# A change to a kernel

A Trainium2 kernel in raw Bass. Each change is traced through the code before it is run; then its result is given, and at the end why.

## The inputs

From the reference program:

~~~python
kernel_name = 'mk_flamingo_gated_d1_seqx_r4_6d0349'
~~~

The reference program's inputs, by name, type and shape:

~~~text
x: float32 [4, 512, 256]
ctx_1024: float32 [4, 1024, 256]
g_xattn: float32 [1]
g_ffn: float32 [1]
L0_xattn_Wq: float32 [256, 256]
L0_xattn_bq: float32 [256]
L0_xattn_Wk: float32 [256, 256]
L0_xattn_bk: float32 [256]
L0_xattn_Wv: float32 [256, 256]
L0_xattn_bv: float32 [256]
L0_xattn_Wo: float32 [256, 256]
L0_xattn_bo: float32 [256]
L0_ffn_gate_w: float32 [256, 8]
L0_ffn_gate_b: float32 [8]
L0_ffn_sw1: float32 [1, 256, 512]
L0_ffn_sb1: float32 [1, 512]
L0_ffn_sw2: float32 [1, 256, 256]
L0_ffn_sb2: float32 [1, 256]
L0_ffn_rw1: float32 [8, 256, 512]
L0_ffn_rb1: float32 [8, 512]
L0_ffn_rw2: float32 [8, 256, 256]
L0_ffn_rb2: float32 [8, 256]
~~~

## The kernel

This version passes the check below. Parts that the changes do not touch are left out, as marked.

~~~python
import math
from contextlib import ExitStack
import concourse.bass as bass
from concourse import mybir
F32 = mybir.dt.float32
F32R = mybir.dt.float32r
BF16 = mybir.dt.bfloat16
I32 = mybir.dt.int32
U32 = mybir.dt.uint32
ALU = mybir.AluOpType
ACT = mybir.ActivationFunctionType
X_AXIS = mybir.AxisListType.X
P = 128
NB, NQ, NK, D = 4, 512, 1024, 256
NH, DH = 16, 16
DT = D // P
QT = NQ // P
# ... lines 18 to 25 left out
NE = 9
NR = NE - 1
FF = 256
EARLY = 2
LATE = NE - EARLY
# ... lines 31 to 33 left out
REGION = NQ * NB + P
SPARES = NR - 1
SLOTS = NR * REGION + SPARES * P
TILES_R = NB * NQ * 2 // P + NR - 1
TAB = 40
ZG = 11
# ... lines 40 to 43 left out
BLK = 512
EPS = 1e-5
SCALE = 1.0 / DH ** 0.5
def build(nc, x, ctx_in, gates, wqkv, bqkv, wo, bo, gate_w, gate_b, wexp, b1, b2, ident, tri, out):
    dram = lambda name, shape, dt: nc.dram_tensor(name, shape, dt, kind="Internal").ap()
    q_parts = dram("q_parts", [NB, 3, D, NQ], BF16)
# ... lines 50 to 53 left out
    acc = dram("acc", [NB * NQ + (1 + SPARES) * P, D], F32)
    w_parts = dram("w_parts", [LATE, P, 2 * WCOLS], F32)
    b1_parts = dram("b1_parts", [3, NE * 4 * P], BF16)
    b2_parts = dram("b2_parts", [3, NE * D], BF16)
    with ExitStack() as es:
        sb = lambda name, shape, dt=F32, st=es: st.enter_context(nc.sbuf_tensor(name, shape, dt))
        ps = lambda name, shape, st=es: st.enter_context(nc.psum_tensor(name, shape, F32))
        sem = lambda name: es.enter_context(nc.semaphore(name))
# ... lines 62 to 66 left out
        zg = sb("zg", [P, ZG, ROW])
        sb("rest", [P, 2 * WCOLS - ZG * ROW])
        W0 = nc.sbuf_base
        sP = ExitStack()
        b2_r = sb("b2_r", [NE, D], F32, sP)
        b1_t = sb("b1_t", [NE * 4, P], F32, sP)
        b2_p = sb("b2_p", [NE, 3, D], BF16, sP)
        b1_p = sb("b1_p", [NE * 4, 3, P], BF16, sP)
        sP.close()
        sb("early_weights", [P, EARLY, WU, UNIT], F32R)
        strip = nc.alloc_sbuf_tensor_at("strip", [MROWS - SROWS, HG, NQ], BF16, offset=W0 + 8192)
# ... lines 78 to 88 left out
        b1_s = sb("b1_s", [P, NE, 4])
# ... lines 90 to 103 left out
        z_names = [("a_in", [P, QT, D], F32), ("zT0", [P, 2, DT, BLK], F32R), ("wo_s", [P, DT, D], F32),
                   ("aT", [P, DT, BLK], F32), ("zT1", [P, 2, DT, BLK], F32R), ("zT2", [P, 2, DT, BLK], F32R),
# ... lines 106 to 109 left out
                   ("slot_f", [P, 2 * QT], F32), ("slot_u", [P, NB, 2 * QT], U32), ("nt2", [P, 2, QT], F32),
                   ("tok", [P, NB * QT], U32), ("spare", [P, 1 + SPARES], U32)]
# ... lines 112 to 114 left out
        brow1 = sb("brow1", [P, NE, 2 * D], BF16, sZ)
        brow2 = sb("brow2", [P, NE, D], BF16, sZ)
        sZ.close()
        a_in, zT0, wo_s, aT, zT1, zT2, zx012, pt, small, cmp, rank, chosen, before, held, uone, slf, slot_f, slot_u, nt2, tok, spare = (
            sb(*a) for a in z_names)
        def lT(b):
            return a_in[0:NR, 0:2].rearrange("e t d -> e (t d)") if b < 3 else cmp[0:NR].rearrange("e a r n -> e (a r n)")
# ... lines 122 to 125 left out
        b_names = [("pr", [P, 4, HG, NQ], F32), ("vt", [P, NG, KT, HG * VW], F32), ("osb", [P, NQ], F32),
                   ("rden", [P, QT * HG], F32), ("ast", [P, 2, QT, HG * DH], F32)]
        pr, vt, osb, rden, ast = (sb(*b, sB) for b in b_names)
        a_last = vt[:, 0].rearrange("p k c -> p (k c)").rearrange("p (t d) -> p t d", d=D)
        over = sum(nbytes(a, t) for _, a, t in a_names) - sum(nbytes(a, t) for _, a, t in z_names + b_names)
# ... lines 131 to 147 left out
        fill = zg[:, ZG - 1]
        spare_ids = zg[:, ZG - 2, 0:SPARES * 8].rearrange("p (k c) -> p k c", c=8)
# ... lines 150 to 154 left out
        ids = sb("ids", [P, TAB], U32)
        LU = -(-(nc.sbuf_base - W0) // (4 * UNIT))
        wall = nc.alloc_sbuf_tensor_at("wall", [P, LU + LATE * WU, UNIT], F32R, offset=W0)
        kq_at = W0 + (LU + (LATE - NG) * WU) * 4 * UNIT
        assert kq_at >= B_END
        kq = nc.alloc_sbuf_tensor_at("kq", [MROWS, NG, HG * (NK + NQ)], BF16, offset=kq_at)
# ... lines 161 to 169 left out
        psS = ps("psS", [P, 2, NQ], pb)
        psO = ps("psO", [P, 2, NQ], pb)
        pb.close()
        psX = ps("psX", [P, 2, BLK])
        psH = ps("psH", [P, 2, 2, BLK])
        psY = ps("psY", [P, 2, BLK])
        psE = psO[:].rearrange("p a t -> p (a t)")
        psL = psO[:, 0]
        psZ, psR, psG, psQ = psX, psH[:, 0], psH[:, 1], psY
# ... lines 179 to 204 left out
        a_ld = sem("a_in"); at_full = sem("at_full"); at_ok = sem("at_ok")
        tail_c = sem("tail_in"); bo_in = sem("bo_in"); b_in = sem("bias_in"); bt_full = sem("bias_turned"); bt_ok = sem("bias_turn_copied"); bp_ok = sem("bias_parts"); bp_c = sem("bias_chain"); io_c = sem("index_chain"); bp_st = sem("bias_stored")
        xb_ok = sem("x_biased"); u_ok = sem("prefix_ok")
        wo_full = sem("wo_full"); wo_taken = sem("wo_taken"); zn_ok = sem("zn_ok"); zt_full = sem("zt_full")
        zt_hi = sem("zt_hi"); zt_ok = sem("zt_ok"); rch = sem("router_chain")
        lg_full = sem("lg_full"); lg_sb = sem("lg_sb"); lt_full = sem("lt_full")
# ... lines 211 to 217 stand in the diff
        wp_hi = sem("staged_hi"); wp_ok = sem("staged_lo"); wp_st = sem("staged_stored"); wl_ld = sem("late_weights_in")
        zg_ld = [sem(f"tile_in{s}") for s in range(ZG)]
        zz_full = sem("tile_turned"); zz_hi = sem("tile_hi"); zz_ok = sem("tile_ok")
        rh_full = sem("tile_h"); rs_ok = sem("tile_silu"); rg_ok = sem("tile_gated")
        rt_full = sem("tile_g_turned"); rt_hi = sem("tile_g_hi"); rt_ok = sem("tile_g_ok")
        id_ok = sem("tile_ids"); ry_full = sem("tile_y"); ry_ok = sem("tile_y_ok"); added = sem("tile_added"); issued = sem("tile_add_issued"); out_st = sem("out_stored")
        def w_at(e):
            return LU + WU * e if e < LATE else WU * (e - LATE)
        def raw_of(e):
            return (e + 1) % NE
# ... lines 228 to 233 left out
        def psB(b):
            return psX if b in (1, 2) else psY
# ... lines 236 to 263 left out
        def score_bank(s, j):
            if isinstance(s, int) and s >= TAIL and j >= 2:
                return psM[:, 1, (j - 2) * NQ:(j - 1) * NQ]
# ... lines 267 to 279 left out
        def _(sp):
# ... lines 281 to 296 left out
            def stores(b, load_next, beside=None):
# ... lines 298 to 302 left out
                for c in range(3):
# ... lines 304 to 311 left out
                    for m in range(DT):
                        sp.wait_ge(k_ok, 2 + 6 * b + 2 * c + m + 1)
                        dst = q_parts[b] if c == 2 else k_parts[b, :, :, c * BLK:(c + 1) * BLK]
                        sp.dma_start(dst[:, m * P:(m + 1) * P, :].rearrange("s p t -> p s t"),
# ... lines 316 to 389 left out
            sp.dma_start(a_in[:], attn[0]).then_inc(a_ld, 16)
            def load_output(b):
                sp.wait_ge(at_full, b)
                sp.dma_start(a_in[:], attn[b]).then_inc(a_ld, 16)
            sp.wait_ge(wp_st, 32 * LATE)
            for u in range(NG):
# ... lines 396 to 398 left out
                if u:
                    sp.wait_ge(s_full, HG * KT * (UNITS - NG + u))
                    late_weights(LATE - NG + u - 1, u - 1)
# ... lines 402 to 404 left out
            late_weights(LATE - 1, NG - 1)
            sp.wait_ge(pv_done, 4 + KT * UNITS)
            sp.wait_ge(bp_st, 16 * 6)
            sp.wait_ge(b2_ok, 1)
            sp.dma_start(b2_sh[0:3], b2_parts[:, NR * D:NE * D]).then_inc(b2_in, 16)
# ... lines 410 to 412 left out
            for e in range(1, LATE - NG):
                late_weights(e, NG + e)
            sp.wait_ge(fill_ok, 2)
            spare_rows = zs[NR * REGION:SLOTS].rearrange("(k p) c -> p k c", p=P)
            sp.dma_start(spare_rows[:, :, 0:264], fill[:, 0:264].unsqueeze(1).to_broadcast([P, SPARES, 264])).then_inc(fill_st, 16)
            sp.dma_start(spare_rows[:, :, 264:272], spare_ids).then_inc(fill_st, 16)
            def store_base(b):
                sp.wait_ge(y_taken, b + 1)
                sp.dma_start(acc[b * NQ:(b + 1) * NQ].rearrange("(t p) d -> p t d", p=P),
                             xs[:, b * QT:(b + 1) * QT]).then_inc(base_st, 16)
            sp.wait_ge(tab_ok, 1)
            for e in range(0, NR, 4):
# ... lines 425 to 431 stand in the diff
            sp.dma_start(brow2[0:3], b2_parts.rearrange("s (e c) -> s e c", e=NE)).then_inc(brow_ld, 16)
            store_base(1)
            sp.wait_ge(sc_last, 16 * 2 * QT)
            sp.wait_ge(fill_st, 16 * (2 + NR))
            sp.wait_ge(tab_ok, 2)
            sp.wait_ge(added, 16)
            def load_tile(i):
                if i >= ZG:
                    sp.wait_ge(ry_ok, i - ZG + 1)
                    sp.wait_ge(id_ok, i - ZG + 1)
                row, = table(mybir.EngineType.SP, T_ROW + i, 1, SLOTS - P)
                sp.dma_start(zg[:, i % ZG], zs[bass.ds(row, P)]).then_inc(zg_ld[i % ZG], 16)
            for i in range(4):
                load_tile(i)
# ... lines 446 to 451 stand in the diff
                sp.dma_start(out[b].rearrange("(p r) d -> p (r d)", p=P),
                             acc[b * NQ:(b + 1) * NQ].rearrange("(p r) d -> p (r d)", p=P)).then_inc(out_st, 16)
            sp.wait_ge(out_st, 16 * NB)
        @block.gpsimd
        def _(pool):
# ... lines 457 to 472 left out
            def split_max(n, parity):
                pool.wait_ge(mt_copied, n + 1)
                nc.gpsimd.tensor_tensor(msb[:, parity, 0], mcp[:], none[:].to_broadcast([HG * QT, P]), ALU.subtract).then_inc(m_chain, 1)
# ... lines 476 to 478 left out
                nc.gpsimd.tensor_tensor(msb[:, parity, 1], mcp[:], none[:].to_broadcast([HG * QT, P]), ALU.subtract).then_inc(m_chain, 1)
# ... lines 480 to 489 left out
            nc.gpsimd.dma_start(wraw[:, 0], wexp[raw_of(NE - 1)]).then_inc(raw_ld[0], 16)
            nc.gpsimd.dma_start(wraw[:, 1], wexp[raw_of(NE - 2)]).then_inc(raw_ld[1], 16)
# ... lines 492 to 511 left out
            nc.gpsimd.iota(tok[:], pattern=[[P, NB * QT]], base=0, channel_multiplier=1).then_inc(io_c, 1)
            nc.gpsimd.iota(spare[:], pattern=[[P, 1 + SPARES]], base=NB * NQ, channel_multiplier=1).then_inc(io_c, 1)
            nc.gpsimd.iota(i_raw[:, 0:NR], pattern=[[REGION // P, NR]], base=0, channel_multiplier=0).then_inc(io_c, 1)
            nc.gpsimd.iota(i_raw[:, NR:NR + P], pattern=[[1, P]], base=0, channel_multiplier=-1).then_inc(io_c, 1)
# ... lines 516 to 521 left out
            nc.gpsimd.tensor_tensor(bo_s, bo_s, tg[:, 0:1].to_broadcast([P, D]), ALU.mult).then_inc(u_ok, 1)
            pool.wait_ge(u_ok, 4)
            def bias_x(b):
                rows = xs[:, b * QT:(b + 1) * QT]
                nc.gpsimd.tensor_tensor(rows, rows, bo_s.unsqueeze(1).to_broadcast([P, QT, D]),
# ... lines 527 to 534 left out
            def stage(e):
                pool.wait_ge(raw_ld[0], 16 * (2 + e))
                nc.gpsimd.tensor_copy(wraw[:, 1].bitcast(F32R), wraw[:, 0]).then_inc(wp_hi, 1)
                pool.wait_ge(wp_hi, e + 1)
                nc.gpsimd.tensor_tensor(wraw[:, 0].bitcast(F32R), wraw[:, 0], wraw[:, 1], ALU.subtract).then_inc(wp_ok, 1)
                pool.wait_ge(wp_ok, e + 1)
                nc.gpsimd.dma_start(w_parts[e, :, 0:WCOLS], wraw[:, 1]).then_inc(wp_st, 16)
                nc.gpsimd.dma_start(w_parts[e, :, WCOLS:2 * WCOLS], wraw[:, 0]).then_inc(wp_st, 16)
# ... lines 543 to 548 stand in the diff
                if 3 <= n < 2 + LATE:
                    raw_in(n - 2)
                split_max(n + 1, (n + 1) % 2)
                if n < EARLY:
                    pool.wait_ge(raw_ld[n], 16)
                    prepare(n, NE - 1 - n, n)
                    if n == 1:
# ... lines 556 to 561 stand in the diff
                for k in range(2):
                    for t in range(QT):
                        nc.gpsimd.indirect_dma_start(
                            out=zs[:, :],
                            out_offset=bass.IndirectOffsetOnAxis(ap=slot_u[:, b, k * QT + t:k * QT + t + 1], axis=0),
                            in_=zx(b)[:, t], in_offset=None, bounds_check=SLOTS - 1).then_inc(sc_done if b < NB - 1 else sc_last, 16)
            pool.wait_ge(pv_done, 4 + KT * UNITS)
# ... lines 569 to 582 stand in the diff
            nc.gpsimd.iota(row_i[:, 64:64 + LAST_DRAIN + DRAIN], pattern=[[DRAIN, LAST_DRAIN // DRAIN + 1], [0, DRAIN]], base=0, channel_multiplier=0).then_inc(io_c, 1)
            nc.gpsimd.iota(row_i[:, 64 + LAST_DRAIN + DRAIN:], pattern=[[0, TAB + 2 - LAST_DRAIN - DRAIN]], base=LAST_DRAIN, channel_multiplier=0).then_inc(io_c, 1)
            pool.wait_ge(io_c, 9)
# ... lines 586 to 595 stand in the diff
                if i % 4 == 0:
                    waits = add_waits(mybir.EngineType.Pool, T_WAIT + i, 4)
                pool.wait_ge(ry_ok, i + 1)
                pool.wait_ge(id_ok, i + 1)
                if i % DRAIN == 0 and i <= LAST_DRAIN:
                    pool.wait_ge(added, 16 * (i + 1))
                else:
                    pool.wait_ge(added, waits[i % 4])
                nc.gpsimd.indirect_dma_start(
                    out=acc[:, :], out_offset=bass.IndirectOffsetOnAxis(ap=ids[:, i:i + 1], axis=0),
                    in_=ysb[:, i % YB], in_offset=None, bounds_check=NB * NQ + (1 + SPARES) * P - 1, compute_op=ALU.add,
                    engine_sem=issued).then_inc(added, 16)
        @block.scalar
        def _(act):
# ... lines 610 to 625 left out
            def biased(b, c):
                for m in range(DT):
                    act.wait_ge(f_full, 6 + 6 * b + 2 * c + m + 1)
                    act.wait_ge(qk_st[c], 32 * (b + 1))
                    nc.scalar.activation(parts[:, c, m, 0], psF[:, m], ACT.Identity,
# ... lines 631 to 691 left out
                        if k == KT - 1 and j == 1:
                            act.wait_ge(pv_done, 4 + KT * (n + 1))
                            nc.scalar.copy(osb[:], psO[:, u % 2]).then_inc(o_copied, 1)
                    for f, b_r in beside_attention.get(router_stage(u, k, last), ()):
                        f(b_r)
# ... lines 697 to 703 stand in the diff
                for k in range(DT):
                    nc.scalar.copy(zT(b)[:, 0, k], psX[:, k]).then_inc(zt_hi, 1)
            def r_logits(b):
                act.wait_ge(lg_full, b + 1)
                act.wait_ge(at_full, max(b + 1, 3))
                if b == 3:
                    act.wait_ge(cw_ok, b)
                nc.scalar.activation(lT(b), (psL if b < 3 else psX[:, 0])[0:NR], ACT.Identity, bias=gb_s[:, 0:1]).then_inc(lg_sb, 1)
            def r_exp(b):
                act.wait_ge(d_ok, b + 1)
# ... lines 714 to 720 stand in the diff
            for u in range(NG):
                unit_exps(NB - 1, u, True)
            def silu(b, j):
                act.wait_ge(h_full, 2 * b + j + 1)
                if b:
                    act.wait_ge(gl_ok, 2 * b - 1 + j)
                nc.scalar.activation(g[:, j], psH[:, j, 0], ACT.Silu, bias=b1_s[:, 0, j:j + 1]).then_inc(sil_ok, 1)
            def gated_high(b, j):
                if b > 1:
                    act.wait_ge(w2_done, b - 1)
                elif b:
# ... lines 732 to 752 stand in the diff
            silu(3, 0)
            silu(3, 1)
            gated_high(3, 0)
            gated_high(3, 1)
# ... lines 757 to 770 left out
            def tile_out(i):
                e, = table(mybir.EngineType.Activation, T_E + i, 1, NE - 1)
# ... lines 773 to 775 left out
                nc.scalar.activation(ysb[:, i % YB], psQ[:, i % 2, 0:D], ACT.Identity,
                                     scale=zg[:, i % ZG, bass.ds(e + D, 1)]).then_inc(ry_ok, 1)
# ... lines 778 to 790 left out
        def _(dve):
# ... lines 792 to 796 left out
            def variances(rows, base):
# ... lines 798 to 800 left out
                chain(last, base + 1)
# ... lines 802 to 804 left out
                chain(last, base + 2)
                V.tensor_scalar(veps[:], mv[:, :, 1], EPS, None, ALU.add).then_inc(var_ok, 1)
            def normalise(rows, dst, done, nth, base):
                dve.wait_ge(std_ok, nth)
                chain(V.reciprocal(rstd[:], std[:]), base + 1)
                chain(V.tensor_tensor(nt[:], rstd[:], rstd[:], ALU.mult), base + 2)
                chain(V.tensor_tensor(nt[:], nt[:], veps[:], ALU.mult), base + 3)
                chain(V.tensor_scalar(nt[:], nt[:], -0.5, 1.5, ALU.mult, ALU.add), base + 4)
                chain(V.tensor_tensor(rstd[:], rstd[:], nt[:], ALU.mult), base + 5)
                for t in range(QT):
                    last = V.tensor_scalar(dst[:, t], rows(t), mv[:, t, 0:1], rstd[:, t:t + 1],
# ... lines 816 to 856 left out
            A_LINKS = 2 + 5
            def phase_a(b, last):
                base = b * A_LINKS + 7
# ... lines 860 to 862 left out
                if not last:
                    dve.wait_ge(x_in, 16 * (NB - 1))
                    variances(x_rows(b + 1), base)
                    residues(b, 1)
                    low(b + 1, 0)
                    normalise(x_rows(b + 1), zA, z_ok, b + 2, base + 2)
# ... lines 869 to 876 left out
            V.tensor_copy(b1_t[:], psO[0:NE * 4, 0, 0:P]).then_inc(bt_ok, 1)
# ... lines 878 to 892 left out
            def unit(b, u, last):
# ... lines 894 to 905 left out
                if last:
                    V.tensor_tensor(a_last[:, :, u * HG * DH:(u + 1) * HG * DH].rearrange("p t (h d) -> p t h d", d=DH),
                                    psO[:, u % 2].rearrange("p (t h v) -> p t h v", h=HG, v=VW)[:, :, :, 0:DH],
                                    rden[:].rearrange("p (t h) -> p t h", h=HG).unsqueeze(3).to_broadcast([P, QT, HG, DH]),
# ... lines 910 to 912 left out
                V.tensor_tensor(ast[:, u % 2].rearrange("p t (h d) -> p (t h) d", d=DH), o[:, :, 0:DH],
                                rden[:].unsqueeze(2).to_broadcast([P, QT * HG, DH]), ALU.mult).then_inc(o_taken, 1)
# ... lines 915 to 919 left out
            def r_sum(b):
                rows = xs[:, b * QT:(b + 1) * QT]
                dve.wait_ge(wo_full, b + 1)
                dve.wait_ge(xb_ok, b + 1)
                V.scalar_tensor_tensor(out=rows, in0=(psX if b < 3 else psY)[:].rearrange("p a (t d) -> p (a t) d", d=D), scalar=tg[:, 0:1],
                                       in1=rows, op0=ALU.mult, op1=ALU.add).then_inc(wo_taken, 1)
                dve.wait_ge(wo_taken, b + 1)
                for t in range(QT):
                    last = V.bn_stats(stats[:, t], xs[:, b * QT + t])
                link(last)
                for t in range(QT):
                    last = V.bn_aggr(mv[:, t], stats[:, t])
                link(last)
            def r_scale(b):
                link(V.tensor_scalar(veps[:], mv[:, :, 1], EPS, None, ALU.add))
                link(V.tensor_scalar(nt[:].bitcast(I32), veps[:].bitcast(I32), 1, None, ALU.logical_shift_right))
                link(V.tensor_scalar(rstd[:].bitcast(I32), nt[:].bitcast(I32), -1.0, 1597463007.0, ALU.mult, ALU.add))
                for _ in range(3):
                    link(V.scalar_tensor_tensor(out=nt2[:, 0], in0=rstd[:], scalar=-0.5, in1=rstd[:], op0=ALU.mult, op1=ALU.mult))
                    link(V.tensor_tensor(nt2[:, 1], nt2[:, 0], veps[:], ALU.mult))
                    link(V.scalar_tensor_tensor(out=rstd[:], in0=nt2[:, 1], scalar=1.5, in1=rstd[:], op0=ALU.add, op1=ALU.mult))
                for t in range(QT):
                    last = V.tensor_scalar(zx(b)[:, t, 0:D], xs[:, b * QT + t], mv[:, t, 0:1], rstd[:, t:t + 1],
                                           ALU.subtract, ALU.mult)
                last.then_inc(zn_ok, 1)
            def r_low(b):
                for k in range(DT):
                    dve.wait_ge(zt_hi, 2 * b + k + 1)
                    V.tensor_tensor(zT(b)[:, 1, k], psX[:, k], zT(b)[:, 0, k].bitcast(F32), ALU.subtract).then_inc(zt_ok, 1)
            def r_shift(b):
                dve.wait_ge(lt_full, b + 1)
                lg = (psL if b < 3 else psX[:, 1])[:, 0:QT * NR].rearrange("p (t e) -> p t e", e=NR)
                link(V.tensor_reduce(small[:, 0], lg, X_AXIS, ALU.max, negate=True))
                V.tensor_tensor(pt[:, 0], lg, small[:, 0].unsqueeze(2).to_broadcast([P, QT, NR]),
                                ALU.add).then_inc(d_ok, 1)
            def r_choose(b):
                dve.wait_ge(ex_ok, b + 1)
                dve.wait_ge(xb_ok, NB)
                link(V.tensor_reduce(small[:, 1], pt[:, 1], X_AXIS, ALU.add))
                link(V.reciprocal(small[:, 2], small[:, 1]))
                link(V.tensor_tensor(pt[:, 2], pt[:, 1], small[:, 2].unsqueeze(2).to_broadcast([P, QT, NR]), ALU.mult))
                other = pt[:, 2].unsqueeze(2).to_broadcast([P, QT, NR, NR])
                own = pt[:, 2].unsqueeze(3).to_broadcast([P, QT, NR, NR])
                more, tie = (cmp[:, i].rearrange("p (t r) n -> p t r n", r=NR) for i in range(2))
                V.tensor_tensor(more, other, own, ALU.is_gt)
                link(V.tensor_tensor(tie, other, own, ALU.is_equal))
                link(V.tensor_tensor(tie, tie, trimask[:].unsqueeze(1).to_broadcast([P, QT, NR, NR]), ALU.mult))
                link(V.tensor_tensor(cmp[:, 0], cmp[:, 0], cmp[:, 1], ALU.add))
                link(V.tensor_reduce(rank[:], cmp[:, 0], X_AXIS, ALU.add))
                link(V.tensor_scalar(chosen[:], rank[:], 1.5, None, ALU.is_lt))
                link(V.scalar_tensor_tensor(out=pt[:, 3].rearrange("p t e -> p (t e)"), in0=rank[:], scalar=1.5,
                                            in1=pt[:, 2].rearrange("p t e -> p (t e)"), op0=ALU.is_lt, op1=ALU.mult))
                V.tensor_scalar(zx(b)[:, :, D:D + NR], pt[:, 3], tg[:, 1:2], None, ALU.mult)
                V.tensor_copy(zx(b)[:, :, D + NR:ROW].bitcast(U32),
                              tok[:, b * QT:(b + 1) * QT].unsqueeze(2).to_broadcast([P, QT, NR])).then_inc(cw_ok, 1)
                if b < NB - 1:
                    link(V.tensor_reduce(held[:], chosen[:].rearrange("p (t e) -> p e t", e=NR), X_AXIS, ALU.add))
                    link(V.tensor_tensor(before[:, b + 1], before[:, b], held[:], ALU.add))
            def r_slots(b):
                dve.wait_ge(px_full, b + 1)
                dve.wait_ge(cw_ok, b + 1)
                flat = psX[:, 1, 0:QT * NR]
                V.scalar_tensor_tensor(out=oh[:, 0].rearrange("p t e -> p (t e)"), in0=rank[:], scalar=0.5, in1=flat,
                                       op0=ALU.is_lt, op1=ALU.mult)
                link(V.scalar_tensor_tensor(out=oh[:, 1].rearrange("p t e -> p (t e)"), in0=rank[:], scalar=1.0, in1=flat,
                                            op0=ALU.is_equal, op1=ALU.mult))
                link(V.tensor_reduce(slot_f[:], oh.rearrange("p k t e -> p (k t) e"), X_AXIS, ALU.add))
                V.tensor_copy(slot_u[:, b], slot_f[:]).then_inc(sl_ok, 1)
            def r_counts():
                count = psX[0:1, 1, QT * NR:(QT + 1) * NR]
# ... lines 990 to 992 left out
            def r_table():
                thr, order, drained = rowc[:, 0:16], rowc[:, 16:16 + TAB], rowc[:, 64:64 + TAB]
                room = cmp[0:1].rearrange("o a r n -> o (a r n)")
                need = room[:, 0:NR * 16].rearrange("o (e j) -> o e j", j=16)
                n_t, ends, n_e = tf[:, 0, 0:NR], tf[:, 0, NR:2 * NR], tf[:, 0, 2 * NR:3 * NR]
                e_f, gone, at = tf[:, 1], tf[:, 2], tf[:, 3]
                link(V.tensor_tensor(need, n_e.unsqueeze(2).to_broadcast([1, NR, 16]),
                                     thr.unsqueeze(1).to_broadcast([1, NR, 16]), ALU.is_gt))
                link(V.tensor_reduce(n_t, need, X_AXIS, ALU.add))
                tri_u = room[:, 0:NR * NR].rearrange("o (r n) -> o r n", n=NR)
                link(V.tensor_tensor(tri_u, n_t.unsqueeze(1).to_broadcast([1, NR, NR]), trimask[0:1], ALU.mult))
                link(V.tensor_reduce(ends, tri_u, X_AXIS, ALU.add))
                link(V.tensor_tensor(ends, ends, n_t, ALU.add))
            def r_table_rest():
# ... lines 1007 to 1011 left out
                link(V.tensor_tensor(over, ends.unsqueeze(1).to_broadcast([1, TAB, NR]),
                                     order.unsqueeze(2).to_broadcast([1, TAB, NR]), ALU.is_le))
                link(V.tensor_reduce(e_f, over, X_AXIS, ALU.add))
                link(V.tensor_tensor(over, over, ends.unsqueeze(1).to_broadcast([1, TAB, NR]), ALU.mult))
# ... lines 1016 to 1021 left out
                link(V.tensor_scalar(at, e_f, LATE - 0.5, -float(LU + LATE * WU), ALU.is_gt, ALU.mult))
                link(V.tensor_scalar(at, at, float(LU), None, ALU.add))
                V.scalar_tensor_tensor(out=tab[:, T_W:T_W + TAB], in0=e_f, scalar=float(WU), in1=at,
                                       op0=ALU.mult, op1=ALU.add).then_inc(tab_ok, 1)
                link(V.scalar_tensor_tensor(out=gone, in0=e_f, scalar=NR - 0.5, in1=gone, op0=ALU.is_lt, op1=ALU.mult))
                link(V.tensor_tensor(gone, gone, drained, ALU.max))
# ... lines 1028 to 1034 stand in the diff
            dve.wait_ge(tail_c, 16)
            dve.wait_ge(tanh_ok, 1)
            dve.wait_ge(u_ok, 4)
            for u in range(NG):
                unit(NB - 1, u, True)
            def gate(b, j):
                dve.wait_ge(sil_ok, 2 * b + j + 1)
                V.scalar_tensor_tensor(out=g[:, j], in0=psH[:, j, 1], scalar=b1_s[:, 0, 2 + j:3 + j],
                                       in1=g[:, j], op0=ALU.add, op1=ALU.mult).then_inc(g_ok, 1)
            def gated_low(b, j):
                dve.wait_ge(gh_ok, 2 * b + j + 1)
                hi, lo = g_parts(b)
                V.tensor_tensor(lo[:, j], g[:, j], hi[:, j].bitcast(F32), ALU.subtract).then_inc(gl_ok, 1)
            def base(b):
                dve.wait_ge(w2_done, b + 1)
# ... lines 1050 to 1081 stand in the diff
            base(2)
            base(3)
            def tile_low(i):
                dve.wait_ge(zz_hi, i + 1)
                V.tensor_tensor(zgT[:, i % 2, 1], psZ[:, i % 2, 0:D].rearrange("p (k t) -> p k t", k=DT),
                                zgT[:, i % 2, 0].bitcast(F32), ALU.subtract).then_inc(zz_ok, 1)
                V.tensor_copy(ids[:, i:i + 1], zg[:, i % ZG, 264:265].bitcast(U32)).then_inc(id_ok, 1)
# ... lines 1089 to 1105 left out
        def _(pe):
# ... lines 1107 to 1114 left out
            def turn_max(n, parity, tiles, first=False):
                pe.wait_ge(m_free, 2 + tiles)
                if not first:
# ... lines 1118 to 1132 left out
            def project(b, c):
# ... lines 1134 to 1149 left out
                for m in range(DT):
# ... lines 1151 to 1157 left out
                    if m == 0 and c == 2 and isinstance(b, int) and b == NB - 1:
                        turn_max(0, 0, TILES, first=True)
# ... lines 1160 to 1168 left out
            tr(psO[0:NE * 4, 0, 0:P], b1_s[:].rearrange("p e m -> p (e m)"), idn[:]).then_inc(bt_full, 1)
# ... lines 1170 to 1179 left out
            def score_tile(s, slot, kt, j):
                if isinstance(s, int) and s >= TAIL:
                    if s == TAIL and j >= 2:
                        pe.wait_ge(m_free, 2 + UNITS * TILES)
                    elif s == TAIL:
# ... lines 1185 to 1247 left out
                    fin = tr(psO[:, u % 2, t * P:(t + 1) * P], osb[:, t * P:(t + 1) * P], idn[:])
                fin.then_inc(ot_full, 1)
            def r_attn(b):
                if b < NB - 1:
# ... lines 1252 to 1268 stand in the diff
                                  start=(k == 0), stop=(k == DT - 1))
                last.then_inc(wo_full, 1)
            def r_turn(b):
                pe.wait_ge(zn_ok, b + 1)
                pe.wait_ge(wo_taken, max(b + 1, 3))
                pe.wait_ge(zt_ok, 2 * b)
                for k in range(DT):
                    for t in range(QT):
                        last = tr(psX[:, k, t * P:(t + 1) * P], zx(b)[:, t, k * P:(k + 1) * P], idn[:])
                last.then_inc(zt_full, 1)
            def r_logits(b):
                pe.wait_ge(zt_ok, 2 * b + 2)
                if b == 0:
                    pe.wait_ge(o_taken, UNITS)
                elif b < 3:
                    pe.wait_ge(d_ok, b)
                for i, (wt, part) in enumerate(((gwH, 0), (gwL, 0), (gwH, 1))):
                    for k in range(DT):
                        last = mm((psL if b < 3 else psX[:, 0])[0:NR], wt[:, k], zT(b)[:, part, k], start=(i == 0 and k == 0),
                                  stop=(i == 2 and k == DT - 1))
                last.then_inc(lg_full, 1)
            def r_lturn(b):
                pe.wait_ge(lg_sb, b + 1)
                for t in range(QT):
                    last = mm((psL if b < 3 else psX[:, 1])[:, t * NR:(t + 1) * NR], lT(b)[:, t * P:(t + 1) * P], idn[0:NR, 0:NR],
                              start=True, stop=True)
                last.then_inc(lt_full, 1)
            def r_prefix(b):
                pe.wait_ge(cw_ok, b + 1)
                if b < 3:
                    pe.wait_ge(zt_ok, 6)
                    pe.wait_ge(sl_ok, b)
                else:
                    pe.wait_ge(d_ok, NB)
                at = psX[:, 1, 0:QT * NR].rearrange("p (t e) -> p t e", e=NR)
                of = chosen[:].rearrange("p (t e) -> p t e", e=NR)
                mm(at, uone[:, 0], of, start=True, stop=False)
                for t in range(QT - 1):
                    mm(at[:, t + 1:], uone[:, 1], of[:, t:t + 1].to_broadcast([P, QT - 1 - t, NR]), start=False, stop=False)
                last = mm(at, uone[:, 1], before[:, b:b + 1].to_broadcast([P, QT, NR]), start=False, stop=True)
                if b == NB - 1:
                    total = psX[:, 1, QT * NR:(QT + 1) * NR]
                    mm(total, uone[:, 1], before[:, b], start=True, stop=False)
                    for t in range(QT):
                        last = mm(total, uone[:, 1], of[:, t], start=False, stop=(t == QT - 1))
# ... lines 1314 to 1321 stand in the diff
            for u in range(NG):
                unit(NB - 1, u, True)
            SH = NE - 1
            def second(b):
                pe.wait_ge(gl_ok, 2 * b + 2)
                if b == 0:
                    pe.wait_ge(b2_in, 16)
                    pe.wait_ge(wo_taken, NB)
                elif b == 1:
                    pe.wait_ge(tab_ok, 1)
                elif b == 2:
                    pe.wait_ge(y_taken, 2)
                else:
                    pe.wait_ge(y_taken, 1)
                for t in range(QT):
                    to = psB(b)[:, t // 2, (t % 2) * D:(t % 2 + 1) * D]
                    mm(to, uone[:, 1], b2_sh[:], start=True, stop=False)
                    for i, (part, gp) in enumerate(((0, 0), (1, 0), (0, 1))):
                        for k in range(DT):
                            last = mm(to, g_parts(b)[gp][:, k, t * P:(t + 1) * P],
# ... lines 1342 to 1374 stand in the diff
            def tile_turn(i):
                pe.wait_ge(zg_ld[i % ZG], 16 * (i // ZG + 1))
                if i >= 2:
                    pe.wait_ge(zz_ok, i - 1)
                for k in range(DT):
                    last = tr(psZ[:, i % 2, k * P:(k + 1) * P], zg[:, i % ZG, k * P:(k + 1) * P], idn[:])
                last.then_inc(zz_full, 1)
            def tile_first(i):
# ... lines 1383 to 1386 left out
                mm(psR[:, i % 2], uone[:, 1], brow1[:, bass.ds(e, 1)].rearrange("s a c -> s (a c)"), start=True, stop=False)
# ... lines 1388 to 1400 left out
            def tile_second(i):
# ... lines 1402 to 1407 left out
                mm(psQ[:, i % 2, 0:D], uone[:, 1], brow2[:, bass.ds(e, 1)].rearrange("s a c -> s (a c)"), start=True, stop=False)
# ... lines 1409 to 1415 left out
            def tile_load(i, n):
                w = table(mybir.EngineType.PE, T_W + i, n, LU + LATE * WU - WU)
                e = table(mybir.EngineType.PE, T_E + i, n, NE - 1)
                for j in range(n):
                    tile_regs[i + j] = w[j], e[j]
            pe.wait_ge(tab_ok, 2)
            tile_load(0, 8)
# ... lines 1423 to 1429 stand in the diff
                if i < TILES_R:
                    tile_first(i)
                    if i % 4 == 3 and i + 5 < TILES_R:
                        tile_load(i + 5, 4)
# ... lines 1434 to 1439 left out
def kernel(x, ctx_1024, g_xattn, g_ffn, L0_xattn_Wq, L0_xattn_bq, L0_xattn_Wk, L0_xattn_bk, L0_xattn_Wv,
# ... lines 1441 to 1453 left out
    arrays = {
# ... lines 1455 to 1462 left out
        "b1": b1.reshape(NE, 4, P).transpose(2, 0, 1),
# ... lines 1464 to 1471 left out
    out = nc.dram_tensor("out", (NB, NQ, D), F32, kind="ExternalOutput").ap()
# ... lines 1473 to 1475 left out
~~~

## The check

Each version is built for the chip and then run in the instruction-level simulator with its race detector on. The run must end, and the outputs must be finite and agree with the reference within bounds. A version can fail by a data race, a semaphore race, a deadlock, NaN or inf, wrong values, a read of memory that it has not written, or a refusal by the build. The simulator fills memory that was never written with NaN and refuses most reads of bytes that still belong to an earlier tile.

## Change 1, to the kernel above

~~~diff
--- before.py
+++ after.py
@@ -211,7 +211,7 @@
         d_ok = sem("d_ok"); ex_ok = sem("ex_ok"); cw_ok = sem("cw_ok")
         px_full = sem("px_full"); sl_ok = sem("slots_ok"); sc_done = sem("scattered"); sc_last = sem("scattered_last")
         tab_ok = sem("table_ok"); fill_ok = sem("fill_ok"); fill_c = sem("fill_chain"); fill_st = sem("fill_stored"); b2_in = sem("shared_bias_in")
-        brow_ld = sem("brow_in"); brow_ok = sem("brow_blank"); b2_ok = sem("shared_bias_blank")
+        brow_ld = sem("brow_in"); b2_ok = sem("shared_bias_blank")
         h_full = sem("h_full"); sil_ok = sem("sil_ok"); g_ok = sem("g_ok")
         gh_ok = sem("gh_ok"); gl_ok = sem("gl_ok"); w2_done = sem("w2_done")
         y_taken = sem("y_taken"); base_st = sem("base_stored")
@@ -425,7 +425,10 @@
                 for row in table(mybir.EngineType.SP, e, 4, SLOTS - P):
                     sp.dma_start(zs[bass.ds(row, P)], fill).then_inc(fill_st, 16)
             store_base(0)
-            sp.wait_ge(brow_ok, 2)
+            sp.wait_ge(h_full, 6)
+            sp.wait_ge(sc_done, 16 * 2 * QT * (NB - 1))
+            for rows_of, n in ((brow1, 2 * D), (brow2, D)):
+                sp.dma_start(rows_of[3:P].bitcast(F32), fill[3:P, 0:n // 2].unsqueeze(1).to_broadcast([P - 3, NE, n // 2])).then_inc(brow_ld, 16)
             b1_rows = b1_parts.rearrange("s (e c) -> s e c", e=NE)
             sp.dma_start(brow1[0:3, 0:NR], b1_rows[:, 1:NE]).then_inc(brow_ld, 16)
             sp.dma_start(brow1[0:3, NR:NE], b1_rows[:, 0:1]).then_inc(brow_ld, 16)
@@ -446,6 +449,8 @@
             store_base(2)
             store_base(3)
             for i in range(4, TILES_R):
+                if i == ZG - 1:
+                    sp.wait_ge(brow_ld, 80)
                 load_tile(i)
             sp.wait_ge(added, 16 * (TILES_R + 1))
             for b in range(NB):
@@ -543,6 +548,15 @@
             def raw_in(e):
                 pool.wait_ge(wp_st, 32 * e)
                 nc.gpsimd.dma_start(wraw[:, 0], wexp[raw_of(e)]).then_inc(raw_ld[0], 16)
+            def blank_rows():
+                pool.wait_ge(wp_st, 32 * LATE)
+                nc.gpsimd.memset(fill, 0.0).then_inc(fill_c, 1)
+                pool.wait_ge(fill_c, 1)
+                nc.gpsimd.tensor_copy(fill[:, 264:272].bitcast(U32), spare[:, 0:1].to_broadcast([P, 8])).then_inc(fill_ok, 1)
+                nc.gpsimd.tensor_copy(spare_ids.bitcast(U32), spare[:, 1:1 + SPARES].unsqueeze(2).to_broadcast([P, SPARES, 8])).then_inc(fill_ok, 1)
+                pool.wait_ge(fill_ok, 2)
+                nc.gpsimd.dma_start(acc[NB * NQ:].rearrange("(k p) d -> p k d", p=P),
+                                    fill[:, 0:D].unsqueeze(1).to_broadcast([P, 1 + SPARES, D])).then_inc(added, 16)
             for n in range(UNITS - 1):
                 if n >= UNITS - NG:
                     bias_x(n - UNITS + NG)
@@ -556,6 +570,8 @@
                         raw_in(0)
                 elif n < 2 + LATE:
                     stage(n - 2)
+                elif n == 3 + LATE:
+                    blank_rows()
             bias_x(NB - 1)
             def scatter(b):
                 pool.wait_ge(sl_ok, b + 1)
@@ -569,14 +585,6 @@
             nc.gpsimd.memset(b2_sh[:], 0.0).then_inc(b2_ok, 1)
             scatter(0)
             scatter(1)
-            pool.wait_ge(wp_st, 32 * LATE)
-            nc.gpsimd.memset(fill, 0.0).then_inc(fill_c, 1)
-            pool.wait_ge(fill_c, 1)
-            nc.gpsimd.tensor_copy(fill[:, 264:272].bitcast(U32), spare[:, 0:1].to_broadcast([P, 8])).then_inc(fill_ok, 1)
-            nc.gpsimd.tensor_copy(spare_ids.bitcast(U32), spare[:, 1:1 + SPARES].unsqueeze(2).to_broadcast([P, SPARES, 8])).then_inc(fill_ok, 1)
-            pool.wait_ge(fill_ok, 2)
-            nc.gpsimd.dma_start(acc[NB * NQ:].rearrange("(k p) d -> p k d", p=P),
-                                fill[:, 0:D].unsqueeze(1).to_broadcast([P, 1 + SPARES, D])).then_inc(added, 16)
             nc.gpsimd.iota(row_i[:, 0:16], pattern=[[P, 16]], base=0, channel_multiplier=0).then_inc(io_c, 1)
             nc.gpsimd.iota(row_i[:, 16:16 + TAB], pattern=[[1, TAB]], base=0, channel_multiplier=0).then_inc(io_c, 1)
             nc.gpsimd.iota(row_i[:, 16 + TAB:64], pattern=[[REGION, NR]], base=0, channel_multiplier=0).then_inc(io_c, 1)
@@ -586,10 +594,6 @@
             nc.gpsimd.tensor_copy(rowc[:], row_i).then_inc(u_ok, 1)
             scatter(2)
             scatter(3)
-            pool.wait_ge(h_full, 6)
-            pool.wait_ge(sc_done, 16 * 2 * QT * (NB - 1))
-            nc.gpsimd.memset(brow1[:].rearrange("p e c -> p (e c)").bitcast(F32), 0.0).then_inc(brow_ok, 1)
-            nc.gpsimd.memset(brow2[:].rearrange("p e c -> p (e c)").bitcast(F32), 0.0).then_inc(brow_ok, 1)
             pool.wait_ge(base_st, 16 * NB)
             pool.wait_ge(tab_ok, 3)
             for i in range(TILES_R):
@@ -697,7 +701,7 @@
             def r_attn(b):
                 act.wait_ge(at_full, b + 1)
                 for k in range(DT):
-                    nc.scalar.activation(aT[:, k], (psX if b < 3 else psY)[:, k], ACT.Identity,
+                    nc.scalar.activation(aT[:, k], (psX if b < 3 else psH[:, 1])[:, k], ACT.Identity,
                                          bias=bq_s[:, 2, k:k + 1]).then_inc(at_ok, 1)
             def r_high(b):
                 act.wait_ge(zt_full, b + 1)
@@ -714,7 +718,7 @@
                 nc.scalar.activation(pt[:, 1], pt[:, 0], ACT.Exp).then_inc(ex_ok, 1)
             beside_attention = {0: ((r_attn, 0),), 2: ((r_attn, 1),), 4: ((r_attn, 2),), 6: ((r_high, 0),), 7: ((r_logits, 0),),
                                 8: ((r_high, 1),), 9: ((r_exp, 0), (r_logits, 1)), 10: ((r_high, 2),),
-                                11: ((r_exp, 1), (r_logits, 2))}
+                                11: ((r_exp, 1),), 12: ((r_logits, 2),)}
             with act.Fori(0, NB - 1) as b:
                 for u in range(NG):
                     unit_exps(b, u, False)
@@ -732,21 +736,21 @@
                     act.wait_ge(h_full, 4)
                 act.wait_ge(g_ok, 2 * b + j + 1)
                 nc.scalar.copy(g_parts(b)[0][:, j], g[:, j]).then_inc(gh_ok, 1)
+            r_attn(3)
             r_exp(2)
             nc.scalar.activation(warm[:], tg_in[:, 1:2], ACT.Silu)
-            r_attn(3)
             silu(0, 0)
+            silu(0, 1)
             gated_high(0, 0)
-            silu(0, 1)
+            r_high(3)
             silu(1, 0)
-            r_high(3)
             gated_high(0, 1)
+            r_logits(3)
             silu(1, 1)
             gated_high(1, 0)
-            r_logits(3)
             r_exp(3)
+            silu(2, 0)
             gated_high(1, 1)
-            silu(2, 0)
             silu(2, 1)
             gated_high(2, 0)
             gated_high(2, 1)
@@ -1028,7 +1032,7 @@
                 V.tensor_scalar(tab[:, T_WAIT:T_WAIT + TAB], gone, 1.0, 16.0, ALU.add, ALU.mult).then_inc(tab_ok, 1)
             beside_attention = {1: ((r_sum, 0), (r_scale, 0)), 3: ((r_sum, 1), (r_scale, 1)), 5: ((r_sum, 2),), 6: ((r_low, 0), (r_scale, 2)),
                                 8: ((r_shift, 0), (r_low, 1)), 9: ((r_choose, 0),), 10: ((r_shift, 1), (r_low, 2)),
-                                11: ((r_slots, 0), (r_choose, 1)), 12: ((r_shift, 2), (r_slots, 1))}
+                                11: ((r_slots, 0),)}
             with dve.Fori(0, NB - 1) as b:
                 for u in range(NG):
                     unit(b, u, False)
@@ -1050,32 +1054,35 @@
                 rows = xs[:, b * QT:(b + 1) * QT]
                 V.scalar_tensor_tensor(out=rows, in0=psB(b)[:].rearrange("p a (t d) -> p (a t) d", d=D), scalar=tg[:, 1:2],
                                        in1=rows, op0=ALU.mult, op1=ALU.add).then_inc(y_taken, 1)
+            r_choose(1)
+            r_shift(2)
+            r_slots(1)
             r_choose(2)
+            r_sum(3)
+            gate(0, 0)
             r_slots(2)
-            gate(0, 0)
+            r_scale(3)
             gated_low(0, 0)
-            r_sum(3)
-            r_scale(3)
             gate(0, 1)
+            r_low(3)
             gate(1, 0)
-            r_low(3)
             gated_low(0, 1)
-            gated_low(1, 0)
             gate(1, 1)
             r_shift(3)
+            gated_low(1, 0)
             r_choose(3)
+            gated_low(1, 1)
             r_slots(3)
             r_counts()
-            gated_low(1, 1)
             gate(2, 0)
+            base(0)
             gate(2, 1)
-            r_table()
-            r_table_rest()
-            base(0)
             gated_low(2, 0)
             gated_low(2, 1)
+            r_table()
+            base(1)
+            r_table_rest()
             gate(3, 0)
-            base(1)
             gate(3, 1)
             gated_low(3, 0)
             gated_low(3, 1)
@@ -1252,17 +1259,18 @@
                     pe.wait_ge(a_ld, 16 * (b + 1))
                 else:
                     pe.wait_ge(o_taken, UNITS + 1)
-                    pe.wait_ge(d_ok, b)
                 if b:
                     pe.wait_ge(wo_taken, b)
                     pe.wait_ge(at_ok, 2 * b)
-                src, dst = (a_in, psX) if b < NB - 1 else (a_last, psY)
+                src, dst = (a_in, psX) if b < NB - 1 else (a_last, psH[:, 1])
                 for k in range(DT):
                     for t in range(QT):
                         last = tr(dst[:, k, t * P:(t + 1) * P], src[:, t, k * P:(k + 1) * P], idn[:])
                 last.then_inc(at_full, 1)
             def r_wo(b):
                 pe.wait_ge(at_ok, 2 * b + 2)
+                if b == NB - 1:
+                    pe.wait_ge(d_ok, b)
                 for t in range(QT):
                     for k in range(DT):
                         last = mm((psX if b < 3 else psY)[:, t // 2, (t % 2) * D:(t % 2 + 1) * D], aT[:, k, t * P:(t + 1) * P], wo_s[:, k],
@@ -1314,8 +1322,7 @@
                 last.then_inc(px_full, 1)
             beside_attention = {0: ((r_attn, 0),), 1: ((r_wo, 0),), 2: ((r_attn, 1),), 3: ((r_wo, 1),), 4: ((r_attn, 2),),
                                 5: ((r_wo, 2),), 6: ((r_turn, 0),), 7: ((r_logits, 0),), 8: ((r_lturn, 0), (r_turn, 1)),
-                                9: ((r_logits, 1),), 10: ((r_lturn, 1), (r_turn, 2)), 11: ((r_prefix, 0), (r_logits, 2)),
-                                12: ((r_lturn, 2), (r_prefix, 1))}
+                                9: ((r_logits, 1),), 10: ((r_lturn, 1), (r_turn, 2)), 12: ((r_prefix, 0),)}
             with pe.Fori(0, NB - 1) as b:
                 for u in range(NG):
                     unit(b, u, False)
@@ -1342,33 +1349,39 @@
                                       w2(SH, part)[:, DT * k:DT * (k + 1)].rearrange("p a c -> p (a c)"),
                                       start=False, stop=(i == 2 and k == DT - 1))
                 last.then_inc(w2_done, 1)
-            def first(b, j):
-                if b:
+            def first(b, j, halves=(0, 1)):
+                if b and 0 in halves:
                     pe.wait_ge(g_ok, 2 * (b - 1) + j + 1)
-                for ab in range(2):
+                for ab in halves:
                     m = 2 * ab + j
                     for i, (wp, zp) in enumerate(((0, 0), (1, 0), (0, 1))):
                         for k in range(DT):
                             last = mm(psH[:, j, ab], w1(SH, wp)[:, 4 * k + m], zT(b)[:, zp, k],
                                       start=(i == 0 and k == 0), stop=(i == 2 and k == DT - 1))
-                last.then_inc(h_full, 1)
+                if 1 in halves:
+                    last.then_inc(h_full, 1)
+            r_logits(2)
+            r_attn(3)
+            r_lturn(2)
             pe.wait_ge(w_ok, EARLY)
-            r_attn(3)
-            first(0, 0)
+            first(0, 0, (0,))
+            r_prefix(1)
+            first(0, 0, (1,))
+            r_wo(3)
             r_prefix(2)
-            r_wo(3)
             first(0, 1)
             first(1, 0)
             r_turn(3)
-            first(1, 1)
+            first(1, 1, (0,))
             r_logits(3)
+            first(1, 1, (1,))
             r_lturn(3)
             first(2, 0)
+            second(0)
+            r_prefix(3)
             first(2, 1)
-            r_prefix(3)
-            second(0)
+            second(1)
             first(3, 0)
-            second(1)
             first(3, 1)
             second(2)
             second(3)
@@ -1423,7 +1436,7 @@
             pe.wait_ge(y_taken, NB - 1)
             pe.wait_ge(g_ok, 2 * NB)
             pe.wait_ge(wl_ld, 16 * LATE)
-            pe.wait_ge(brow_ld, 48)
+            pe.wait_ge(brow_ld, 80)
             tile_turn(0)
             tile_turn(1)
             for i in range(TILES_R + 2):
~~~

### Trace

1. Hunks in order.
 - Semaphore `brow_ok` is dropped.
 - SP: `wait_ge(brow_ok, 2)` becomes waits on `h_full` 6 and `sc_done`, plus two SBUF-to-SBUF DMAs from `fill` into partitions 3..127 of `brow1` and `brow2`. SP also waits `brow_ld` 80 before `load_tile(10)`.
 - Pool: the blanking of `fill`, `spare_ids` and the tail of `acc` moves into loop trip n == 10. The two brow memsets go.
 - ACT: `r_attn(3)` reads `psH[:, 1]`; `r_logits(2)` moves to stage 12; the tail is reordered.
 - DVE: stages 11 and 12 lose `r_choose(1)`, `r_shift(2)` and `r_slots(1)` to the tail, which is reordered.
 - PE: `r_attn(3)` writes `psH[:, 1]`, and its `d_ok` wait goes to `r_wo(3)`. `first` gains `halves`. The tail is reordered and waits `brow_ld` 80.

2. brow DMA shapes. `brow1[3:P]` is [125, 9, 512] bf16, and bitcast it is [125, 9, 256] F32. `fill[3:P, 0:256]` broadcast over 9 matches; `brow2` gives 128. Ids in `fill` start at column 264, so only zeros are copied. No dtype cast occurs, so an SP-issued DMA is legal. A repeated source is allowed, and each destination element is named once. Per the Trainium skill's DMA page, 125 partitions spread over 5 engines. That is 225 runs each, far below the descriptor limit.

3. Who writes `fill` first? `memset(fill)` then `wait_ge(fill_c, 1)`, then copies that raise `fill_ok` to 2. SP passes `sp.wait_ge(fill_ok, 2)` before its spare rows, hence before the brow DMAs.

4. Is trip 10 too early for `fill`? `zg` followed by `rest` spans 2*WCOLS, which suggests it lies over `wraw`. `stage(n - 2)` runs for n = 2..8, that is e = 0..6, two stores each: 7 * 32 = 224. `blank_rows` waits `wp_st` 224, so every staging store has landed. `raw_in` ends at e = 6. `spare` is written by an iota placed before the loop. The `io_c` wait that covers it would be in left-out lines 516 to 521; the moved copy has the same iota before it.

5. Can `fill` be overwritten while brow reads it? It is `zg[:, 10]`, and only `load_tile(10)` is first to refill it. SP waits `brow_ld` 80 at i == 10. Increments: two blanks, two `brow1` rows, one `brow2` row, 5 * 16 = 80, so 80 means all five landed. Slot 9 (`spare_ids`) is covered by `fill_st` 16 * (2 + NR), and the `acc` store by `added` 16.

6. Are the bytes under `brow1`/`brow2` free? They need 9216 + 4608 = 13824 bytes over the z list (lines 112 to 114 are not shown). `a_in`, `zT0` and `wo_s` take 4096 + 8192 + 2048. `h_full` 6 comes from `first(2, 1)`, after `r_lturn(2)`, `r_wo(3)` and the earlier `first` calls on PE, whose matmuls complete in order. Did the old memset also have `scatter(3)`, hence `sl_ok` 4, in front? Yes. SP passes `tab_ok` 1 first. Its increment must precede the `r_table` increments, and PE's `second(1)` takes the same value as freeing `psX`, which points to `r_counts`, after `r_slots(3)`. `base(0)`, waited on through `store_base(0)`, also follows `r_slots(3)` on DVE. With SP's wait on `sc_done` for the scatters' reads, that closes it. The blanks and the three-row loads touch different partitions.

7. PSUM for `r_attn(3)`. Is `psH[:, 1]` free? PE waits `o_taken` UNITS + 1, so the last unit is normalised and its exponentials have read the scores. `psL` is `psO[:, 0]`. The d_ok guard moved to the `psY` writer suggests `psO` lies under `psY`, so `r_lturn(2)` may follow `r_attn(3)`; the allocation lines before `psS` are not shown. ACT reads `psH[:, 1]` while PE fills `psH[:, 0]` in `first(0, 0)`: different banks. `first(0, 1)` writes `psH[:, 1]` after `r_wo(3)`, which waits `at_ok` 8, so both ACT reads are over.

8. `r_wo(3)` into `psY`: `d_ok` 3 follows `r_shift(2)`, the last reader of `psL`. Nothing lost by the moved wait.

9. `psX`. `r_prefix(1)` waits `sl_ok` 1 and `r_prefix(2)` waits `sl_ok` 2. `r_turn(3)` overwrites bank 1 after `zn_ok` 4, from `r_scale(3)`; DVE has `r_slots(2)` before that, with linked reads. `r_logits(3)` needs `zt_ok` 8, `r_prefix(3)` needs `d_ok` 4, `second(1)` needs `tab_ok` 1. Each reuse has a wait.

10. Small router buffers. `r_choose(1)` overwrites `chosen` and `rank` after `r_slots(0)` waited `px_full` 1. `r_shift(2)` overwrites `pt[:, 0]` after `r_choose(1)` saw `ex_ok` 2. `r_exp(2)` overwrites `pt[:, 1]` after `d_ok` 3, later than `r_choose(1)`. `r_slots(1)` precedes `r_choose(2)`. `lT(3)` in `cmp` waits `cw_ok` 3.

11. Deadlock inside the attention stages: ACT at stage 12 waits `lg_full` 3, which PE raises only after its units. Could ACT still owe PE work? `osb` is copied before the stage call. `router_stage` is left out; if stage 12 is the last k of unit 3, nothing is owed. DVE stage 11 waits on PE stage 12 (`r_prefix(0)`), which needs only `cw_ok` 1 and `zt_ok` 6 from DVE stages 9 and 10. No cycle in the printed lines.

12. Deadlock in the tail.
 - `r_choose(1)` lets `r_prefix(1)` run; `r_lturn(2)` lets `r_shift(2)` run. ACT `r_attn(3)` then `r_exp(2)` lets `r_choose(2)` run.
 - `r_wo(3)` gives `r_sum(3)`. `silu(0, 0)` gives `gate(0, 0)`, and `r_prefix(2)` gives `r_slots(2)` and `r_scale(3)`.
 - `silu(0, 1)` needs `first(0, 1)`, which waits on nothing further. `gated_high(0, 0)` has `g_ok` 1.
 - Middle: `r_turn(3)`, `r_high(3)`, `r_low(3)`; `silu(1, 0)` with `gl_ok` 1. `r_logits(3)` on PE needs `zt_ok` 8 and ACT answers. `first(1, 1, (1,))` raises `h_full` 4 for `silu(1, 1)` and `gated_high(1, 0)`.
 - `silu(2, 0)` needs `h_full` 5 and `gl_ok` 3; `first(2, 0)` needs `g_ok` 3. `gated_high(1, 1)` needs `g_ok` 4, from `gate(1, 1)`.
 - `second(0)` needs `gl_ok` 2; `r_prefix(3)` then frees `r_slots(3)`. `second(1)` needs `gl_ok` 4 and `tab_ok` 1, both ahead of `gate(2, 0)` on DVE.
 - Last: `base(0)` needs `w2_done` 1, `gated_high(2, 0)` the same, `base(1)` `w2_done` 2, `gated_high(3, 0)` `w2_done` 2. It drains.

13. Counting orders: `h_full`, `sil_ok`, `g_ok`, `gh_ok` and `gl_ok` still rise in (b, j) order. `first(…, (0,))` raises nothing and keeps the `g_ok` wait; the `(1,)` half follows the same j.

14. Forecast: no fault found. The riskiest new access is the SP blanking that reads `fill` and overlays z buffers. `sp.wait_ge(h_full, 6)`, `sp.wait_ge(sc_done, 16 * 2 * QT * (NB - 1))`, the earlier `fill_ok` and `tab_ok` waits and `sp.wait_ge(brow_ld, 80)` close it. Residual doubt rests on left-out allocation and stage lines. A pass is expected.

Verdict before the run: it passes the check (chance of passing: 80 in 100).

### Result

The version passed the check. It also gave the right result on a Trainium2 chip.

## Why change 1 passed

A near version failed with a data race:

~~~text
RaceCondition: Single-core race (core 0)
WRITE(zg) without proper synchronization with prior op READ(zg) that updates brow_in to 16, but this WRITE only waited on brow_in >= 0. Both are SDMA packets (numbered per (queue, engine) ring, over the whole run, in the order their producers registered them): prior is packets on HWDGE queue of SP (qSPDynamicHW) engines 0,1,2,3,4 (#368 on engine 0); current is packets on HWDGE queue of SP (qSPDynamicHW) engines 0,1,2,3,4,5,6,7,8,9,10,11,12,13,14,15 (#386 on engine 0): the two DMAs spray these bytes over their engines differently (or the simulator does not know which engine moves which byte of  [cut]
[cut]
~~~

From that version to this one:

~~~diff
--- before.py
+++ after.py
@@ -450,4 +450,6 @@
             store_base(3)
             for i in range(4, TILES_R):
+                if i == ZG - 1:
+                    sp.wait_ge(brow_ld, 80)
                 load_tile(i)
             sp.wait_ge(added, 16 * (TILES_R + 1))
~~~

The new blanking reads `fill`, which is `zg[:, ZG - 1]`, that is slot 10, as the source of two SP DMAs that each add 16 to `brow_ld`. `load_tile(i)` writes `zg[:, i % ZG]`, so i = 10 is the first load to overwrite those bytes. For i = 10 the `if i >= ZG` waits inside `load_tile` do not run, and `fill_st` and `added` cover only the earlier readers of `fill`.

The line that holds is `sp.wait_ge(brow_ld, 80)` under `if i == ZG - 1`. Five DMAs raise `brow_ld` (two blanks, two `brow1` loads, one `brow2` load), so 80 means that all have completed.

The near version lacks just those two lines. Its message names a WRITE of `zg` against a READ of `zg` "that updates brow_in to 16", with the writer having "only waited on brow_in >= 0". The READ is the first blank, on engines 0 to 4; the WRITE is likely `load_tile(10)`, on engines 0 to 15. The rule comes from the message and from the Trainium skill's DMA page: two DMAs from one queue that spray the shared bytes over their engines differently, as here, are not ordered by that queue, and the full semaphore count is what orders them. PE's own `brow_ld` wait does not hold SP's queue.

The trace in hindsight. The forecast was right. Step 5 decided it: it named `load_tile(10)` as the first refill of slot 10 and counted 5 * 16 = 80, which the near version's message bears out. Step 2's five engines agree with the message's engines 0 to 4, and 25 partitions times 9 runs is 225.

Steps 4, 6, 7 and 11 leaned on left-out lines: the layout of `zg` over `wraw`, the `io_c` wait, the z-list offsets, the place of `psO`, the place of the `tab_ok` 1 increment, and `router_stage`. The pass settles these doubts for the simulator's run; the chip run shows a right result there, which does not by itself prove each ordering.

To carry over. When a preset buffer that is also a load slot gains a new DMA reader, find the first load that refills that slot and check that its issuing queue waits for the reader's full semaphore count, even when both DMAs are issued from the same queue but spray the shared bytes over their engines differently.
